# A change to a kernel

A Trainium2 kernel in Tile. Each change is traced through the code before it is run; then its result is given, and at the end why.

## The inputs

From the reference program:

~~~python
kernel_name = 'mk_gnn_resnorm_d4_gnn_r8_b444d9'
~~~

The reference program's inputs, by name, type and shape:

~~~text
x: float32 [12500, 128]
src: int32 [200000]
dst: int32 [200000]
edge_attr_32: float32 [200000, 32]
edge_attr_32_n2: float32 [200000, 32]
edge_attr_50: float32 [200000, 50]
edge_type_16: int32 [200000]
edge_weight: float32 [200000]
L0_gnn_fw1: float32 [50, 128]
L0_gnn_fb1: float32 [128]
L0_gnn_fw2: float32 [128, 128]
L0_gnn_fb2: float32 [128]
L0_gnn_aw1: float32 [128, 128]
L0_gnn_ab1: float32 [128]
L0_gnn_aw2: float32 [128, 128]
L0_gnn_ab2: float32 [128]
L0_gnn_ow1: float32 [128, 128]
L0_gnn_ob1: float32 [128]
L0_gnn_ow2: float32 [128, 128]
L0_gnn_ob2: float32 [128]
L2_gnn_W1: float32 [128, 128]
L2_gnn_b1: float32 [128]
L2_gnn_W2: float32 [128, 128]
L2_gnn_b2: float32 [128]
L3_gnn_weight: float32 [8, 128, 128]
L3_gnn_comp: float32 [16, 8]
L3_gnn_attn_w1: float32 [320, 128]
L3_gnn_attn_b1: float32 [128]
L3_gnn_attn_w2: float32 [128, 1]
L3_gnn_attn_b2: float32 [1]
L3_gnn_update: float32 [128, 128]
~~~

## The kernel

This version passes the check below. Parts that the changes do not touch are left out, as marked.

~~~python
from contextlib import ExitStack
import concourse.bass as bass
import concourse.tile as tile
from concourse import mybir
from concourse.masks import make_identity
from concourse._compat import with_exitstack
F32 = mybir.dt.float32
BF16 = mybir.dt.bfloat16
I32 = mybir.dt.int32
AF = mybir.ActivationFunctionType
OP = mybir.AluOpType
AX = mybir.AxisListType
PSUM = bass.MemoryType.PSUM
DRAM = bass.MemoryType.DRAM
P = 128
N = 12500
D = 128
E = 200000
NB = 98
NP = NB * P
NW = NP + P
GE = 512
J = GE // P
NG = -(-E // GE)
EP = NG * GE
T = NG * J
NDF = 50
AHEAD = 3
HALF = 24
K = 4
ZF = 18
AC = 64
RL = 8
# ... lines 34 to 40 stand in the diff
NBASIS = 8
DE = 32
class Consts:
    def __init__(self, nc, pool):
        self.ident = pool.tile([P, P], F32, name="ident")
        make_identity(nc, self.ident)
        self.row = pool.tile([P, P], F32, name="row")
        nc.gpsimd.iota(self.row, pattern=[[1, P]], base=0, channel_multiplier=0,
                       allow_small_or_imprecise_dtypes=True)
# ... lines 50 to 56 stand in the diff
        self.eps = pool.tile([P, 1], F32, name="eps")
        nc.vector.memset(self.eps, EPS)
        self.zero = pool.tile([P, 1], F32, name="zero_c")
        nc.vector.memset(self.zero, 0.0)
        self.before = pool.tile([P, P], BF16, name="before")
        nc.vector.tensor_scalar(self.before, self.row, self.nodes[:, 0:1], None, op0=OP.is_lt)
def bcast(ap, n, parts=P):
    return bass.AP(tensor=ap.tensor, offset=ap.offset, ap=[[0, parts], [1, n]])
def column(ap, n):
    return bass.AP(tensor=ap.tensor, offset=ap.offset, ap=[[1, n], [1, 1]])
def blocks(ap):
    return ap.rearrange("(b p) d -> p b d", p=P)
def by_partition(ap):
    return ap[:NP].rearrange("(p b) d -> p b d", p=P)
def groups_of(n, step):
    return [(a, min(step, n - a)) for a in range(0, n, step)]
def load_const(nc, pool, ap, shape, name, queue=None):
    t = pool.tile(shape, F32, name=name)
    (queue or nc.sync).dma_start(t, ap)
    return t
def most_node(g):
    return N * ((g + AHEAD) * GE / E) ** 2
def last_group_of(b):
    g = 0
    while most_node(g + 1) < P * b - 0.5:
        g += 1
    return g
def least_group_of(b):
    return min(NG - 1, -(-int(E * (P * b / N) ** 0.5) // GE) + AHEAD)
def dense_plan():
    def degree(e):
        return E * E / (2 * N * max(e, 1))
    def columns(c):
        for k in (4, 2, 1, 0):
            inner, edges = (HW - 1) * degree((c + max(k, 1)) * P), k * P or P // 2
# ... lines 92 to 95 left out
    for _ in range(HBATCHES):
        first, units = c * P, []
        while (k := columns(c)) is not None:
            e = c * P + (0 if k else P // 2)
            if N * (e * e - first * first) / E ** 2 + 4.5 * (e - first) ** 0.5 / degree(e) + 1 > HS - HW:
# ... lines 101 to 115 left out
HK = HB * HS // P
HBLOCKS = int(N * (HC * P / E) ** 2 - 20) // P
class Edges:
    def __init__(self, tc, c, i, pool):
        self.nc, self.c, self.i = tc.nc, c, i
        self.at = pool.tile([P, T], I32, name="at")
        self.drel = pool.tile([P, T], F32, name="drel")
        self.base = pool.tile([1, NG], I32, name="base")
        self.fits = pool.tile([1, 1], I32, name="fits")
        self.dense_at = pool.tile([P, HC], F32, name="dense_at")
        self.dense_key = pool.tile([P, HC], F32, name="dense_key")
        self.dense_lo = pool.tile([P, HC], F32, name="dense_lo")
        self.dense_w = pool.tile([P, HC], F32, name="dense_w")
        self.dense_base = pool.tile([1, UNITS], I32, name="dense_base")
        self.dense_off = pool.tile([1, UNITS], I32, name="dense_off")
    def load_more(self, pool, queue):
        self.w = pool.tile([P, T], F32, name="wgt")
        queue.dma_start(self.w, self.i["w_c"])
        self.rel = pool.tile([P, T], I32, name="rel")
        queue.dma_start(self.rel, self.i["rel_c"])
    def steps(self, wk, ps):
        nc, c, i = self.nc, self.c, self.i
        def one(tag):
            return wk.tile([P, 1], F32, name=tag, tag=tag)
        def by_group(tag):
            return ps.tile([P, NG], F32, name=tag, tag=tag)
        src = wk.tile([P, T], I32, name="src_in")
        dst = wk.tile([P, T], I32, name="dst_in")
        over = wk.tile([P, T], F32, name="over")
        fits_f = wk.tile([1, 1], F32, name="fits_f")
        nc.sync.dma_start(dst, i["dst_c"])
        nc.sync.dma_start(self.base, i["dst_r"][:, 0:1].rearrange("g o -> o g"))
        flat = i["dst_r"].rearrange("g e -> (g e)")
        for k, a, n, u, m in KINDS:
            of = flat[a * P:(a + n) * P].rearrange("(u e) -> u e", u=m)[:, 0:1]
            nc.sync.dma_start(self.dense_base[:, u:u + m], of.rearrange("u o -> o u"))
        nc.sync.dma_start(src, i["src_c"])
        nc.sync.dma_start(self.dense_w, i["w_c"][:, :HC])
        late = wk.tile([1, NG], F32, name="late")
        nc.gpsimd.iota(late, pattern=[[1, NG]], base=AHEAD, channel_multiplier=0,
                       allow_small_or_imprecise_dtypes=True)
# ... lines 157 to 169 stand in the diff
        of_half = wk.tile([1, HC, 2], F32, name="of_half")
        of_batch = wk.tile([1, UNITS], F32, name="of_batch")
        for k, a, n, u, m in KINDS:
            nc.vector.tensor_copy(of_half[:, a:a + n, :].rearrange("o c h -> o (c h)").rearrange("o (u k) -> o u k", u=m),
                                  first[:, u:u + m, None].to_broadcast([1, m, 2 * n // m]))
        half = wk.tile([1, 2, P], F32, name="half")
        nc.vector.memset(half, 0.0)
        for h in range(2):
            nc.vector.memset(half[:, h, h * (P // 2):(h + 1) * (P // 2)], 1.0)
        pu = by_group("pu")[:, :HC]
        for h in range(2):
            nc.tensor.matmul(pu, half[:, h, :], of_half[:, :, h], start=h == 0, stop=h == 1)
        yield
        for batch in DENSE:
            a = UNIT[batch[0][0]]
            n = sum(1 if k else 2 for _, k in batch)
            nc.vector.tensor_copy(of_batch[:, a:a + n], first[:, a:a + 1].to_broadcast([1, n]))
        nc.vector.tensor_tensor(of_batch, first, of_batch, op=OP.subtract)
        nc.vector.tensor_copy(self.dense_off, of_batch)
        far, near = wk.tile([1, 1], F32, name="far"), wk.tile([1, 1], F32, name="near")
        nc.vector.tensor_reduce(far, of_batch, axis=AX.X, op=OP.max)
        nc.vector.tensor_reduce(near, of_batch, axis=AX.X, op=OP.min)
        nc.vector.tensor_scalar(far, far, float(HS - HW), None, op0=OP.is_le)
        nc.vector.scalar_tensor_tensor(far, near, 0.0, far, op0=OP.is_ge, op1=OP.mult)
        yield
        nc.vector.tensor_tensor(self.drel.rearrange("p (g j) -> p g j", j=J),
                                dst.rearrange("p (g j) -> p g j", j=J),
                                pb[:, :, None].to_broadcast([P, NG, J]), op=OP.subtract)
        yield
        most, least, good = one("most"), one("least"), one("good")
        nc.vector.tensor_reduce(most, self.drel, axis=AX.X, op=OP.max)
        yield
        whole, rest = E // P, E % P
        nc.vector.tensor_reduce(least, self.drel[:, :whole], axis=AX.X, op=OP.min)
# ... lines 204 to 207 left out
        nc.vector.tensor_tensor(over.rearrange("p (g j) -> p g j", j=J),
                                self.drel.rearrange("p (g j) -> p g j", j=J),
                                px[:, :, None].to_broadcast([P, NG, J]), op=OP.subtract)
# ... lines 211 to 221 left out
        pg = by_group("pb")
        nc.tensor.matmul(pg[0:1, 0:1], good, c.ones[:, 0:1], start=True, stop=True)
# ... lines 224 to 231 left out
        nc.vector.scalar_tensor_tensor(self.at, src, float(NB), hi, op0=OP.mult, op1=OP.add)
# ... lines 233 to 235 left out
        nc.vector.scalar_tensor_tensor(late, late, N * (GE / E) ** 2, base, op0=OP.mult, op1=OP.is_ge)
# ... lines 237 to 239 left out
        nc.vector.scalar_tensor_tensor(few, base[:, gs:gs + 1], P * HALF - 0.5, few, op0=OP.is_ge, op1=OP.mult)
        nc.vector.scalar_tensor_tensor(few, base[:, GH:GH + 1], P * HBLOCKS - 0.5, few, op0=OP.is_ge, op1=OP.mult)
# ... lines 242 to 244 left out
def gather(nc, pool, table, idx, name="xg"):
# ... lines 246 to 251 left out
def one_hot(nc, c, pool, at, dtype, width=P, name="oh"):
    oh = pool.tile([P, J, width], dtype, name=name)
# ... lines 254 to 265 left out
class Sums:
    def __init__(self, nc, pool, tag, one_bank=False):
        self.nc, self.pool, self.tag, self.n, self.one_bank = nc, pool, tag, 0, one_bank
        self.bank = pool.tile([P, 4, P], F32, name="pa", tag=tag, bufs=1) if one_bank else None
    def of(self, x, oh):
        if self.n % 4 == 0 and not self.one_bank:
            self.bank = self.pool.tile([P, 4, P], F32, name="pa", tag=self.tag)
        pa = self.bank[:, self.n % 4, :]
        self.n += 1
        for j in range(J):
            self.nc.tensor.matmul(pa, x[:, j, :], oh[:, j, :], start=j == 0, stop=j == J - 1)
        return pa
class Bases:
    def __init__(self, engine, row, name, most=NP - 1):
        self.engine, self.row, self.name, self.most, self.of, self.n = engine, row, name, most, {}, 0
# ... lines 281 to 290 left out
def add_window(nc, acc, pa, bases, g, width=P):
    to = acc[:, bass.ds(bases[g], width)]
    nc.vector.tensor_add(to, to, pa)
# ... lines 294 to 304 left out
    nc.vector.tensor_tensor(to, off, at, op=OP.add)
# ... lines 306 to 312 left out
def fill_zero(zero, acc, queue, part=None):
    flat = acc.rearrange("(p r) d -> p (r d)", p=P)
    step = NW // ZF
    for k in range(ZF) if part is None else (part,):
        queue.dma_start(flat[:, k * step:(k + 1) * step], zero)
# ... lines 318 to 346 left out
def kernel_body(ctx: ExitStack, tc: tile.TileContext, i, out):
    nc = tc.nc
    consts = ctx.enter_context(tc.tile_pool(name="consts", bufs=1))
    dram = ctx.enter_context(tc.tile_pool(name="dram", bufs=1, space=DRAM))
# ... lines 351 to 359 left out
    counts, weights = (dram.tile([HBATCHES * P, NB * HS], F32, name=f"dense_{n}") for n in ("counts", "weights"))
# ... lines 361 to 390 left out
    xp = ctx.enter_context(tc.tile_pool(name="xp", bufs=1))
# ... lines 392 to 462 left out
    with tc.manual_schedule(), tc.tile_pool(name="n0", bufs=3) as wk, tc.tile_pool(name="prep", bufs=1) as fp, \
            tc.tile_pool(name="prep_ps", bufs=1, space=PSUM) as eps, tc.tile_pool(name="n0p", bufs=2, space=PSUM) as ps:
# ... lines 465 to 467 left out
    def finish_steps(last_step, first, apart, lowest=0, apart_from=0, ready=0):
        at, free, early = {}, first, list(range(apart_from))
        for b in reversed(range(apart_from, NB)):
            last = NG - 1 - max(lowest, last_group_of(b)) + last_step
            while early and max(free, ready) + apart <= last:
                free = at[early.pop()] = max(free, ready)
                free += apart
            free = at[b] = max(free, last)
            free += apart
        for b in reversed(early):
            at[b] = free = max(free, ready)
            free += apart
        return at
    class Blocks:
        def __init__(self, starts):
            self.todo = {}
            self.starts = starts
        def stage(self, after, f):
            for b, s in self.starts.items():
                self.todo.setdefault(s + after, []).append((f, b))
        def run(self, s):
            for f, b in self.todo.pop(s, ()):
                f(b)
        @property
        def end(self):
            return max(self.todo, default=-1)
    def moments(pool, xb):
        st = pool.tile([P, 6], F32, name="st", tag="st")
        nc.vector.bn_stats(st, xb)
        mv = pool.tile([P, 2], F32, name="mv", tag="mv")
        nc.vector.bn_aggr(mv, st)
        return mv
    def root(pool, mv):
        rs = pool.tile([P, 1], F32, name="rs", tag="rs")
        nc.scalar.activation(rs, mv[:, 1:2], AF.Sqrt, bias=c.eps)
        return rs
    def normed(pool, xb, mv, rs):
        nc.vector.reciprocal(rs, rs)
        off = pool.tile([P, 1], F32, name="off1", tag="off1")
        nc.vector.scalar_tensor_tensor(off, mv[:, 0:1], -1.0, rs, op0=OP.mult, op1=OP.mult)
# ... lines 508 to 522 stand in the diff
        return table.rearrange("(b p) f -> p b f", p=P)[:, r * HB:(r + 1) * HB, h * HS:(h + n) * HS]
    def layers_0_and_1(wk, small, dn, ps):
        low_groups = least_group_of(HALF)
        low_blocks = -(-int(most_node(low_groups - 1) + P + 1) // P)
        dense = dn.tile([P, NB, HS], F32, name="dense", tag="dense", bufs=1)
        nc.vector.memset(dense, 0.0)
        zero = acc[:, :NW // ZF]
        nc.sync.dma_start(upper[NP:], zero[:, :D])
        fill = [(a, k) for a in sums for k in range(ZF)]
        fixed = ps.tile([P, 4, P], F32, name="fixed", tag="fixed", bufs=1)
        before = fixed[:, 3, :]
        nc.vector.tensor_copy(before, c.before)
        group_sums = Sums(nc, ps, "pa", one_bank=True)
        first_bases = Bases(nc.vector, ed.base, "first")
        def big(tag, bufs=3, dtype=F32, shape=None):
            return wk.tile(shape or [P, J, P], dtype, name=tag, tag=tag, bufs=bufs)
# ... lines 539 to 551 stand in the diff
        def b_add(b):
            xb = x[:, b, :]
            nc.vector.scalar_tensor_tensor(xb, xb, 2.0, fixed[:, 1, :], op0=OP.mult, op1=OP.add)
            nc.vector.tensor_add(xb, xb, w.ob2)
            bst[b]["mv"] = moments(small, xb)
        def b_root(b):
            bst[b]["rs"] = root(small, bst[b]["mv"])
        def b_norm(b):
            normed(small, x[:, b, :], bst[b].pop("mv"), bst[b].pop("rs"))
        def b_store(b):
            if b >= HALF:
                nc.sync.dma_start(row_block(upper, b), x[:, b, :])
            if b < low_blocks:
                nc.sync.dma_start(row_block(lower, b), x[:, b, :])
        for after, f in ((11, b_store), (8, b_norm), (7, b_root), (6, b_add), (4, b_out), (3, b_silu),
                         (1, b_hidden), (0, b_copy)):
            blk.stage(after, f)
        deg_row = acc[0:1, :]
        win_bases = Bases(nc.sync, ed.base, "second")
        deg_bases = Bases(nc.vector, ed.base, "degree")
        comp = small.tile([NBASIS, NREL], F32, name="comp", tag="comp", bufs=1)
        nc.scalar.dma_start(comp, i["L3_gnn_compT"])
# ... lines 574 to 580 stand in the diff
            nc.sync.dma_start(t[:, :n], i["src_c"][:, q * SC:q * SC + n])
            f = small.tile([P, SC], F32, name="src_f", tag="src_f", bufs=2)
            nc.scalar.copy(f[:, :n], t[:, :n])
            srcs[q] = f
        L1 = NG + 1
        dts, hs, xgs, ms, ohs, phs, pws, pas = ({} for _ in range(8))
        rows, wins, pairs, pasts, tos, pcs, cnts, pms, msgs, rel = ({} for _ in range(10))
        s = 0
        todo = DenseSteps(dn, ps, dense, fixed, L1 + 10, blk.end + 4)
        while s < L1 + NG - GH + 10 or s <= blk.end or s <= todo.end:
            def group(stage, start=0):
                g = NG - 1 - (s - start - stage)
                return g if (GH if start else 0) <= g < NG else None
            if (n := s - 6) in range(0, NB, 7):
                load_x(NB - 7 - n, 7)
            if (g := group(0)) is not None:
                dts[g] = big("dt")[:NDF].rearrange("p j e -> p (j e)")
                nc.sync.dma_start(dts[g], i["dfT"][:, g * GE:(g + 1) * GE])
                if s > 20 and fill:
                    a, k = fill.pop(0)
                    fill_zero(zero, a, nc.sync, k)
            if (g := group(3)) is not None:
                hs[g] = big("h").rearrange("p j e -> p (j e)")
                nc.scalar.activation(hs[g], phs.pop(g), AF.Silu, bias=w.fb1)
                xgs[g] = gather(nc, gp, tables[0], ed.at[:, cols(g)])
            if (g := group(5)) is not None:
                pw = pws[g] = ps.tile([P, J, D], F32, name="pw", tag="pw", bufs=3)
                nc.tensor.matmul(pw, w.ones3, w.fb2, start=True, stop=False)
                h = hs.pop(g)
                for j in range(J):
                    nc.tensor.matmul(pw[:, j, :], h[:, j * P:(j + 1) * P], w.fw2, start=False, stop=j == J - 1)
            if (g := group(8)) is not None:
                pas[g] = group_sums.of(ms.pop(g), ohs.pop(g))
            if (g := group(7)) is not None:
# ... lines 615 to 621 left out
            if (g := group(11)) is not None:
                add_window(nc, acc, pas.pop(g), first_bases, g)
# ... lines 624 to 632 left out
            if (g := group(2, L1)) is not None:
                if s <= NG + 6:
                    pair = dn.tile([P, 2, J, P], BF16, name="dense_hi", tag="dense_hi", bufs=4)
# ... lines 636 to 638 left out
                k = g * J % SC
                one_hots_on_act(pair, rows.pop(g), ed.drel[:, cols(g)], srcs[g * J // SC][:, k:k + J])
                pasts[g] = small.tile([P, J], F32, name="past", tag="past")
                nc.scalar.activation(pasts[g], ed.at[:, cols(g)], AF.Identity, bias=c.nodes[:, NB:NB + 1], scale=-1.0)
            if (g := group(0, L1)) is not None:
# ... lines 644 to 648 left out
                if g * J // SC not in srcs:
                    sources(g * J // SC)
# ... lines 651 to 665 left out
            if (g := group(7, L1)) is not None:
                msg = gp.tile([P, J, D], F32, name="xg", tag="xg")
                nc.scalar.copy(msg, pms.pop(g))
                msgs[g] = msg
            if (g := group(8, L1)) is not None:
                scatter_add(nc, sums, tos.pop(g), msgs.pop(g), (NG - 1 - g) * J)
            t = s - L1
            if t in relation_at:
                k = relation_at[t]
                rel[k] = wt = big("dt", shape=[NBASIS, 512])
                nc.scalar.dma_start(wt, bases_of[:, k * 512:(k + 1) * 512])
            if t - 2 in relation_at:
                k = relation_at[t - 2]
                wt = rel[k]
                rel[k] = pr = ps.tile([NREL, 512], F32, name="pw", tag="pw", bufs=3)
                nc.tensor.matmul(pr, comp, wt, start=True, stop=True)
            if t - 3 in relation_at:
                k = relation_at[t - 3]
                wr = big("h", shape=[NREL, 512])
                nc.scalar.copy(wr, rel.pop(k))
                nc.scalar.dma_start(wrel_d[:, k * 512:(k + 1) * 512], wr)
            todo.give(s, deg_row)
            blk.run(s)
            s += 1
        for a, k in fill:
            fill_zero(zero, a, nc.sync, k)
        nc.sync.dma_start(deg_d, deg_row)
    class DenseSteps:
        def __init__(self, dn, ps, dense, fixed, first_weights, first_products):
            self.dn, self.ps, self.dense, self.fixed = dn, ps, dense, fixed
            self.key = dn.tile([P, NB * HW], F32, name="dense_row", tag="dense_row", bufs=1)
            nc.gpsimd.iota(self.key, pattern=[[1, NB * HW]], base=0, channel_multiplier=0,
                           allow_small_or_imprecise_dtypes=True)
            self.offs = Bases(nc.vector, ed.dense_off, "dense_off", HS - HW)
            self.degs = Bases(nc.vector, ed.dense_base, "dense_deg")
            self.rows = Bases(nc.sync, ed.dense_base, "dense_win")
# ... lines 702 to 708 stand in the diff
                        n = 2 if k + 1 < len(units) and units[k][1] * units[k + 1][1] and \
                            units[k][1] + units[k + 1][1] <= 4 else 1
                        s = int(t)
                        for u in units[k:k + n]:
                            self.later(self.given, s, self.make, kind, u)
                            self.later(self.given, s + 1, self.multiply, kind, u)
# ... lines 715 to 722 stand in the diff
                start = first_products + r * (NB + 8)
                self.later(self.given, start - 3, self.load_rows, r)
                for k, h in enumerate(reversed(range(NB))):
                    if h % 2:
                        self.later(self.given, start + k, self.load, r, h - 1)
                    self.later(self.taken, start + k + 3, self.line_up, h)
                    self.later(self.given, start + k + 3, self.turn, h)
                    self.later(self.taken, start + k + 4, self.copy, h)
                    self.later(self.given, start + k + 5, self.product, h)
                    self.later(self.taken, start + k + 6, self.add_rows, h)
            self.end = max(max(self.taken), max(self.given))
        def later(self, when, s, f, *args):
            when.setdefault(s, []).append((f, args))
        def take(self, s):
            for f, args in self.taken.pop(s, ()):
                f(*args)
        def give(self, s, deg_row):
            self.deg_row = deg_row
            for f, args in sorted(self.given.pop(s, ()), key=lambda fa: fa[0] == self.make):
                f(*args)
        def tile(self, tag, n, dtype, bufs=4):
            t = self.dn.tile([P, n * (4 // mybir.dt.size(dtype))], dtype, name=tag, tag=tag, bufs=bufs)
            return t[:, :n]
        def make(self, kind, unit):
            c0, n = unit
            n = n or 1
            dtype = F32 if kind else BF16
            made = self.made[c0] = []
            for col in range(c0, c0 + n):
                lo = self.tile("dense_lo", P, dtype)
                hi = self.tile("dense_hi", J * P, dtype)[:, :NB * HW]
                if kind:
                    nc.vector.tensor_scalar(lo, c.row, ed.dense_lo[:, col:col + 1], None, op0=OP.is_equal)
                    nc.vector.tensor_scalar(hi, self.key, ed.dense_key[:, col:col + 1], ed.dense_w[:, col:col + 1],
                                            op0=OP.is_equal, op1=OP.mult)
                else:
                    for to, of, at in ((lo, c.row, ed.dense_lo), (hi, self.key, ed.dense_key)):
                        nc.scalar.activation(to, of, AF.Abs, bias=at[:, col:col + 1], scale=-1.0)
                        nc.scalar.activation(to, to, AF.Relu, bias=c.ones[:, 0:1], scale=-1.0)
                made.append((lo, hi))
            if kind:
                ones = self.ones[c0] = self.dn.tile([P, J, HW], BF16, name="dense_one", tag="dense_one", bufs=4)
                for j in range(n):
                    nc.vector.tensor_scalar(ones[:, j, :], c.row[:, :HW], ed.dense_at[:, c0 + j:c0 + j + 1], None,
                                            op0=OP.is_equal)
        def multiply(self, kind, unit):
            c0, n = unit
            made, ones, out = self.made.pop(c0), self.ones.pop(c0, None), self.sums.setdefault(c0, [])
            for part in (slice(0, P),) if n else (slice(0, P // 2), slice(P // 2, P)):
                pk = self.ps.tile([P, J * P], F32, name="du", tag="du", bufs=2)
                for j, (lo, hi) in enumerate(made):
                    nc.tensor.matmul(pk[:, :NB * HW], lo[part], hi[part], start=j == 0, stop=j == len(made) - 1)
                if kind:
                    for j in range(len(made)):
                        nc.tensor.matmul(pk[0:1, NB * HW:NB * HW + HW], c.one_b[part], ones[part, j, :],
                                         start=j == 0, stop=j == len(made) - 1)
                out.append(pk)
        def add(self, kind, unit):
            c0, n = unit
            for u, pk in enumerate(self.sums.pop(c0), UNIT[c0]):
                to = self.dense[:, :, bass.ds(self.offs[u], HW)]
                nc.vector.tensor_tensor(to, to, pk[:, :NB * HW].rearrange("p (h n) -> p h n", n=HW), op=OP.add)
                if kind:
                    add_window(nc, self.deg_row, pk[0:1, NB * HW:NB * HW + HW], self.degs, u, HW)
        def store(self, kind, b):
            nc.sync.dma_start((weights if kind else counts)[b * P:(b + 1) * P, :],
                              self.dense.rearrange("p h n -> p (h n)"))
        def clear(self, k):
            half = self.dense.rearrange("p h n -> p (h n)")[:, k * NB * HS // 2:(k + 1) * NB * HS // 2]
            nc.scalar.copy(half, c.zero.to_broadcast([P, NB * HS // 2]))
        def load_rows(self, r):
            self.nodes = self.dn.tile([P, HK, D], F32, name="dense_x", tag="dense_x", bufs=1)
            for b, units in enumerate(DENSE[r * HB:(r + 1) * HB]):
                k = b * HS % P
                nc.sync.dma_start(self.nodes[k:k + HS, b * HS // P, :],
                                  lower[bass.ds(self.rows[UNIT[units[0][0]]], HS), :])
        def load(self, r, h):
# ... lines 800 to 806 stand in the diff
        def turn(self, h):
            line = self.line.pop(h).rearrange("p b n -> p (b n)")
            pt = self.turned[h] = self.ps.tile([P, HK, P], F32, name="pa", tag="pa", bufs=1)
            for k in range(HK):
                nc.tensor.transpose(pt[:, k, :], line[:, k * P:(k + 1) * P], c.ident)
        def copy(self, h):
            self.at[h] = self.dn.tile([P, HK, P], F32, name="dense_t", tag="dense_t")
            nc.scalar.copy(self.at[h], self.turned.pop(h))
        def product(self, h):
            at = self.at.pop(h)
            po = self.out[h] = self.fixed[:, h % 2, :]
            for k in range(HK):
                nc.tensor.matmul(po, at[:, k, :], self.nodes[:, k, :], start=k == 0, stop=k == HK - 1)
        def add_rows(self, h):
            nc.vector.tensor_add(x[:, h, :], x[:, h, :], self.out.pop(h))
    def one_hots_on_act(pair, row, at, src):
        for j in range(J):
            nc.scalar.activation(pair[:, 0, j, :], c.row, AF.Abs, bias=at[:, j:j + 1], scale=-1.0)
        for j in range(J):
            nc.scalar.activation(pair[:, 1, j, :], row[:, j, :], AF.Abs, bias=src[:, j:j + 1], scale=-1.0)
        flat = pair.rearrange("p a j e -> p (a j e)")
        nc.scalar.activation(flat, flat, AF.Relu, bias=c.ones[:, 0:1], scale=-1.0)
    def twins_by_group(small, ahead, eq, before, past, at):
        nc.vector.tensor_tensor(ahead, eq, before[:, None, :].to_broadcast([P, J, P]), op=OP.mult)
        n = small.tile([P, J], F32, name="n_ahead", tag="n_ahead")
        nc.vector.tensor_reduce(n, ahead, axis=AX.X, op=OP.add)
        nc.vector.scalar_tensor_tensor(n, n, 0.0, past, op0=OP.is_gt, op1=OP.mult)
        to = small.tile([P, J], I32, name="to", tag="to", bufs=9)
        nc.vector.tensor_tensor(to, n, at, op=OP.add)
        return to
    def nodes_1(wk, small, ps):
        parts = groups_of(NB - 4, 4) + [(NB - 4, 2), (NB - 2, 1), (NB - 1, 1)]
        clear = groups_of(NW, -(-NW // len(parts)))
        loaded, mvs, rss = {}, {}, {}
        def load(q):
# ... lines 842 to 848 left out
        for s in range(len(parts) + 3):
# ... lines 850 to 879 left out
            for a, n in clear[s:s + 1]:
                nc.scalar.activation(acc[0:1, a:a + n], acc[0:1, a:a + n], AF.Identity, scale=0.0)
    def layers_2_and_3(wk, kp, small, ps):
        def const(ap, shape, name):
            return load_const(nc, kp, ap, shape, name, nc.scalar)
        ed.load_more(kp, nc.scalar)
# ... lines 886 to 888 left out
        wrel = kp.tile([P, NREL, D], F32, name="wrel")
# ... lines 890 to 893 left out
        def part(tag, bufs=1):
# ... lines 895 to 898 left out
        blk = Blocks(finish_steps(7, 0, 3, GH, HBLOCKS, ROUNDS * (NB + HB) + 2))
        bst = {b: {} for b in range(NB)}
        into = rel_table.rearrange("(p b r) d -> b p r d", r=NREL, p=P)
        def b_turn(b):
            t = bst[b]
# ... lines 904 to 906 left out
        def b_turned(b):
            t = bst[b]
            t["xt"] = part("xt")
            nc.scalar.copy(t["xt"], nodes[:, 0, :])
        def b_parts(b):
            t = bst[b]
# ... lines 913 to 915 left out
        def b_out(b):
            t = bst[b]
            nc.tensor.matmul(nodes[:, 1, :], t.pop("a"), w1, start=True, stop=False)
            nc.tensor.matmul(nodes[:, 1, :], t.pop("m"), w2, start=False, stop=True)
        def b_leak(b):
            t = bst[b]
# ... lines 922 to 926 left out
        def b_root(b):
            bst[b]["rs"] = root(small, bst[b]["mv"])
        def b_norm(b):
            normed(small, x[:, b, :], bst[b].pop("mv"), bst[b].pop("rs"))
        def b_again(b):
            nc.tensor.transpose(nodes[:, 2, :], x[:, b, :], c.ident)
            nc.sync.dma_start(row_block(table3, b), x[:, b, :])
            bst[b]["deg"] = part("deg", 2)
            nc.sync.dma_start(bst[b]["deg"], deg_d[:, b * P:(b + 1) * P].to_broadcast([P, P]))
        def b_turned_again(b):
            t = bst[b]
            t["x3"] = part("x3")
            nc.scalar.copy(t["x3"], nodes[:, 2, :])
        def b_relations(b, r):
            t = bst[b]
# ... lines 942 to 946 left out
        def b_rows(b, r):
            t = bst[b]
# ... lines 949 to 954 left out
        for after, f in ((12, lambda b: b_rows(b, 8)), (11, lambda b: b_rows(b, 0)),
                         (11, lambda b: b_relations(b, 8)), (10, lambda b: b_relations(b, 0)),
                         (9, b_turned_again), (8, b_again), (7, b_norm), (6, b_root), (5, b_leak), (3, b_out),
                         (2, b_parts), (1, b_turned), (0, b_turn)):
            blk.stage(after, f)
        third, group_sums = Bases(nc.vector, ed.base, "third"), Sums(nc, ps, "pa")
        rows_done = T
        def relation_rows(until):
            nonlocal rows_done
# ... lines 964 to 966 left out
        dense_sums = [ps.tile([P, HB, HS], F32, name=f"dense_sums{r}", tag=f"dense_sums{r}", bufs=1)
# ... lines 968 to 971 left out
        def load_dense(queue=nc.sync):
# ... lines 973 to 975 left out
            t = wk.tile([P, HB, 2, HS], F32, name="dense_w_in", tag="dense_w_in", bufs=3)
# ... lines 977 to 979 left out
        def dense_step(s):
# ... lines 981 to 987 left out
            elif 0 <= (b := s - len(turns) - 2) < HBATCHES:
                add_window(nc, acc, dense_sums[b // HB][:, b % HB, :], dense_rows, UNIT[DENSE[b][0][0]], HS)
        ohs, xgs, pas = {}, {}, {}
        s = 0
        while s < NG - GH + 7 or s <= blk.end:
# ... lines 993 to 995 left out
            if (g := group(0)) is not None:
                xgs[g] = gather(nc, gp, tables[2], ed.at[:, cols(g)])
                ohs[g] = one_hot_weighted(nc, c, buffer("oh", 5), ed.drel[:, cols(g)], ed.w[:, cols(g)])
            if (g := group(2)) is not None:
                pas[g] = group_sums.of(xgs.pop(g), ohs.pop(g))
            if (g := group(6)) is not None:
                add_window(nc, acc, pas.pop(g), third, g)
# ... lines 1003 to 1010 left out
        alpha = kp.tile([P, NREL], F32, name="alpha")
        attention_of_relations(kp, small, nodes, alpha)
# ... lines 1013 to 1032 left out
        for after, f in ((6, c_store), (5, c_norm), (4, c_root), (3, c_add), (1, c_turn), (0, c_copy)):
            blk.stage(after, f)
        fourth, group_sums = Bases(nc.vector, ed.base, "fourth"), Sums(nc, ps, "pa")
        att_done = T
        def attention(until):
            nonlocal att_done
# ... lines 1039 to 1047 left out
        while s < NG + 7 or s <= blk.end:
# ... lines 1049 to 1051 left out
            if (g := group(0)) is not None:
                xgs[g] = gather(nc, gp, rel_table, ed.at[:, cols(g)])
# ... lines 1054 to 1057 left out
            if (g := group(2)) is not None:
                pas[g] = group_sums.of(xgs.pop(g), ohs.pop(g))
            if (g := group(6)) is not None:
                add_window(nc, acc, pas.pop(g), fourth, g)
            blk.run(s)
            s += 1
    def attention_of_relations(kp, small, pn, alpha):
# ... lines 1065 to 1072 left out
        wa = load_const(nc, kp, aw1[0:D, :], [D, D], "wa", nc.scalar)
        wb = load_const(nc, kp, aw1[D:2 * D, :], [D, D], "wb", nc.scalar)
        wc = load_const(nc, kp, aw1[2 * D:, :], [2 * DE, D], "wc", nc.scalar)
        ba = load_const(nc, kp, column(i["L3_gnn_attn_b1"], D), [P, 1], "ba", nc.scalar)
        wv = load_const(nc, kp, i["L3_gnn_attn_w2"], [D, 1], "wv", nc.scalar)
        bv = load_const(nc, kp, bcast(i["L3_gnn_attn_b2"], 1, NREL), [NREL, 1], "bv", nc.scalar)
# ... lines 1079 to 1097 left out
    def filters(ps, wk, dt, h_name="h"):
# ... lines 1099 to 1109 left out
    def filtered(ps, wk, h, xg):
        pw = filter_rows(ps, h)
        m = wk.tile([P, J, D], F32, name="m")
        nc.vector.tensor_mul(m, pw, xg)
        return m
    def any_order(message, keys, key, accs, rows=None):
        with tc.tile_pool(name="gl", bufs=2) as ld, tc.tile_pool(name="gw", bufs=2) as wk, \
                tc.tile_pool(name="gps", bufs=1, space=PSUM) as ps, tc.For_i(0, NG, 1) as it:
# ... lines 1118 to 1134 left out
        at = wk.tile([P, J], I32, name=f"at_{name}")
        nc.vector.tensor_copy(at, idx[:, bass.ds(it * J, J)])
        return gather(nc, wk, table, at, name)
    def weighted(it, wk, xg, weight):
# ... lines 1139 to 1141 left out
        nc.vector.tensor_tensor(m, xg, ww[:, :, None].to_broadcast([P, J, D]), op=OP.mult)
        return m
    def collect(accs):
        with tc.tile_pool(name="kl", bufs=2) as ld, tc.tile_pool(name="kps", bufs=2, space=PSUM) as ps:
# ... lines 1146 to 1163 left out
    def layer0_any():
        with tc.tile_pool(name="gz", bufs=1) as zp:
# ... lines 1166 to 1169 left out
        def message(it, ld, wk, ps):
            dt = ld.tile([NDF, GE], F32, name="dt")
            nc.sync.dma_start(dt, i["dfT"][:, bass.ds(it * GE, GE)])
            return filtered(ps, wk, filters(ps, wk, dt), rows_of(it, wk, tables[0], ed.at, "xg"))
        with tc.tile_pool(name="dk", bufs=1) as kp:
            any_order(message, i["dst_r"], load_dst(kp), general[0])
        collect(general[0])
    def layer1_any():
        with tc.tile_pool(name="dk", bufs=1) as kp:
            dst = load_dst(kp)
            def message(it, ld, wk, ps):
                return rows_of(it, wk, tables[1], dst, "xg")
            src = kp.tile([P, T], I32, name="src")
            nc.sync.dma_start(src, i["src_c"])
            any_order(message, i["src_r"], src, sums, ed.at)
        with tc.tile_pool(name="wr", bufs=2) as wk, tc.tile_pool(name="wrp", bufs=2, space=PSUM) as ps:
# ... lines 1186 to 1188 left out
    def layer2_any():
        def message(it, ld, wk, ps):
            return weighted(it, wk, rows_of(it, wk, tables[2], ed.at, "xg"), ed.w)
        with tc.tile_pool(name="dk", bufs=1) as kp:
            any_order(message, i["dst_r"], load_dst(kp), general[1])
        collect(general[1])
        with tc.tile_pool(name="qw", bufs=1) as wk, tc.tile_pool(name="qh", bufs=3) as hot, tc.tile_pool(name="qps", bufs=1, space=PSUM) as ps:
# ... lines 1196 to 1203 left out
            pd = ps.tile([P, NB], F32, name="pd")
# ... lines 1205 to 1211 left out
    def layer3_any(row_of, alpha):
        def message(it, ld, wk, ps):
            return weighted(it, wk, rows_of(it, wk, rel_table, row_of, "xg"), weight)
        with tc.tile_pool(name="dk", bufs=1) as kp:
            weight = kp.tile([P, T], F32, name="att")
            for a in range(0, T, AC):
                t = attention_any(kp, alpha, a)
                n = min(AC, T - a)
                nc.vector.tensor_copy(weight[:, a:a + n], t[:, :n])
            any_order(message, i["dst_r"], load_dst(kp), general[2])
        collect(general[2])
    def nodes0():
        with tc.tile_pool(name="m0", bufs=3) as wk, tc.tile_pool(name="m0s", bufs=1) as sp, \
                tc.tile_pool(name="m0p", bufs=2, space=PSUM) as ps:
# ... lines 1226 to 1234 left out
    def nodes1():
        with tc.tile_pool(name="m1", bufs=3) as wk, tc.tile_pool(name="m1s", bufs=1) as sp:
# ... lines 1237 to 1248 left out
    def nodes2(alpha):
        with tc.tile_pool(name="m2", bufs=2) as wk, tc.tile_pool(name="m2s", bufs=1) as sp, \
                tc.tile_pool(name="m2p", bufs=1, space=PSUM) as ps:
# ... lines 1252 to 1334 left out
            pb = ps.tile([P, NREL], F32, name="pv")
            nc.tensor.matmul(pb, al.to_broadcast([NREL, P]), c.ident[:NREL, :NREL], start=True, stop=True)
            nc.vector.tensor_copy(alpha, pb)
# ... lines 1338 to 1347 left out
    def nodes3():
        with tc.tile_pool(name="m3s", bufs=1) as sp, tc.tile_pool(name="m3p", bufs=3, space=PSUM) as ps:
            norm = Norm(tc, c, x, sp, "norm3")
            for b0, n in groups_of(NB, 4):
                pt = ps.tile([P, 4, D], F32, name="pt")
                for b in range(n):
                    nc.tensor.transpose(pt[:, b, :], acc_of(b0, n)[:, b, :], c.ident)
                xs = x[:, b0:b0 + n, :]
                nc.vector.scalar_tensor_tensor(xs, pt[:, :n], 0.0, xs, op0=OP.max, op1=OP.add)
                norm.blocks(b0, n)
                whole = min(n, N // P - b0)
                nc.sync.dma_start(blocks(out[b0 * P:(b0 + whole) * P, :]), x[:, b0:b0 + whole, :])
                if whole < n:
                    nc.sync.dma_start(out[N // P * P:N, :], x[:N % P, N // P, :])
    def any_edges():
        with tc.tile_pool(name="gf", bufs=1) as fp:
            ed.load_more(fp, nc.sync)
            w.deg = fp.tile([P, NB], F32, name="deg")
            for b0, n in groups_of(NB, 14):
                load_x(b0, n)
            any_layers()
    def any_layers():
        layer0_any()
        nodes0()
        nc.vector.memset(acc, 0.0)
        layer1_any()
        nodes1()
        layer2_any()
        with tc.tile_pool(name="at", bufs=1) as ap:
            alpha = ap.tile([P, NREL], F32, name="alpha")
            row_of = ap.tile([P, T], I32, name="row_of")
            nc.vector.scalar_tensor_tensor(row_of, ed.at, float(NREL), ed.rel, op0=OP.mult, op1=OP.add)
            nodes2(alpha)
            layer3_any(row_of, alpha)
# ... lines 1382 to 1389 stand in the diff
          "L0_gnn_fw1", "L0_gnn_fb1", "L0_gnn_fw2", "L0_gnn_fb2", "L0_gnn_aw1", "L0_gnn_ab1", "L0_gnn_aw2",
          "L0_gnn_ab2", "L0_gnn_ow1", "L0_gnn_ob1", "L0_gnn_ow2", "L0_gnn_ob2", "L2_gnn_b1",
          "L2_gnn_b2", "L3_gnn_weight", "L3_gnn_attn_w1", "L3_gnn_attn_b1",
          "L3_gnn_attn_w2", "L3_gnn_attn_b2", "L3_gnn_update"]
_TURNED = ["L2_gnn_W1", "L2_gnn_W2", "L3_gnn_comp"]
def laid_out(inputs):
    import numpy as np
    def padded(a, n, fill):
        return np.concatenate([a, np.full((n - a.shape[0],) + a.shape[1:], fill, a.dtype)])
    def columns(a):
        return a.reshape(NG, J, P).transpose(2, 0, 1).reshape(P, T)
    a = {n: np.asarray(v) for n, v in inputs.items()}
    out = {n: a[n] for n in _AS_IS}
    out |= {n + "T": a[n].T for n in _TURNED}
    x = padded(a["x"], NP, 0)
    out["x"] = x.reshape(NB, P, D).transpose(1, 0, 2).reshape(P, NB * D)
    out["xT"] = x.T
    out["dfT"] = padded(a["edge_attr_50"], EP, 0).T
    src = padded(a["src"], EP, NP - 1)
    out["src_c"], out["src_r"] = columns(src), src.reshape(NG, GE)
    out["dst_c"] = columns(padded(a["dst"], EP, -1))
    out["dst_r"] = padded(a["dst"], EP, NP - 1).reshape(NG, GE)
    out["rel_c"] = columns(padded(a["edge_type_16"], EP, 0))
    out["w_c"] = columns(padded(a["edge_weight"], EP, 0))
    return {n: np.ascontiguousarray(v) for n, v in out.items()}
def kernel(**inputs):
    import concourse.bacc as bacc
    from concourse.bass_utils import run_bass_kernel_spmd
    nc = bacc.Bacc("TRN2", target_bir_lowering=False, num_devices=1)
    arrays, args = {}, {}
    for name, a in laid_out(inputs).items():
        arrays[f"in_{name}"] = a
        args[name] = nc.dram_tensor(f"in_{name}", a.shape, mybir.dt.from_np(a.dtype),
                                    kind="ExternalInput").ap()
    out = nc.dram_tensor("out", (N, D), F32, kind="ExternalOutput").ap()
# ... lines 1425 to 1428 left out
~~~

## The check

Each version is built for the chip and then run in the instruction-level simulator with its race detector on. The run must end, and the outputs must be finite and agree with the reference within bounds. A version can fail by a data race, a semaphore race, a deadlock, NaN or inf, wrong values, a read of memory that it has not written, or a refusal by the build. The simulator fills memory that was never written with NaN and refuses most reads of bytes that still belong to an earlier tile. Tile gives a tile its slot at its first write; tiles of one tag take their slots in the order in which the code first writes them, while other ready work may be reordered; a deadlock over slots is found when the kernel is built.

## Change 1, to the kernel above

~~~diff
--- before.py
+++ after.py
@@ -34,7 +34,7 @@
 EPS = 1e-5
 HW = 5
 HS = 32
-HB = 12
+HB = 16
 ROUNDS = 2
 HBATCHES = HB * ROUNDS
 NREL = 16
@@ -50,7 +50,7 @@
         self.nodes = pool.tile([P, NB + 1], F32, name="nodes")
         nc.gpsimd.iota(self.nodes, pattern=[[P, NB + 1]], base=0, channel_multiplier=1,
                        allow_small_or_imprecise_dtypes=True)
-        self.ones = pool.tile([P, P], F32, name="ones")
+        self.ones = pool.tile([P, 1], F32, name="ones")
         nc.vector.memset(self.ones, 1.0)
         self.one_b = pool.tile([P, 1], BF16, name="one_b")
         nc.vector.memset(self.one_b, 1.0)
@@ -157,13 +157,15 @@
         yield
         base = wk.tile([1, NG], F32, name="base_f")
         nc.vector.tensor_copy(base, self.base)
+        ones = wk.tile([1, P], F32, name="ones_row")
+        nc.vector.memset(ones, 1.0)
         pb = by_group("pb")
-        nc.tensor.matmul(pb, c.ones[0:1, :], base, start=True, stop=True)
+        nc.tensor.matmul(pb, ones, base, start=True, stop=True)
         step = wk.tile([1, NG], F32, name="step")
         nc.vector.memset(step, float(P))
         nc.vector.tensor_tensor(step[:, :NG - 1], base[:, 1:], base[:, :NG - 1], op=OP.subtract)
         px = by_group("px")
-        nc.tensor.matmul(px, c.ones[0:1, :], step, start=True, stop=True)
+        nc.tensor.matmul(px, ones, step, start=True, stop=True)
         yield
         first = wk.tile([1, UNITS], F32, name="first_f")
         nc.vector.tensor_copy(first, self.dense_base)
@@ -508,15 +510,17 @@
         nc.scalar.activation(xb, xb, AF.Identity, bias=off, scale=rs)
     def row_block(table, b):
         return table[b * P:(b + 1) * P, :]
+    gp = None
     def windows():
+        nonlocal gp
         with tc.manual_schedule():
-            with tc.tile_pool(name="pa", bufs=3) as wk, tc.tile_pool(name="pas", bufs=4) as small, \
+            with tc.tile_pool(name="xg", bufs=6) as gp, tc.tile_pool(name="pa", bufs=3) as wk, tc.tile_pool(name="pas", bufs=4) as small, \
                     tc.tile_pool(name="pd", bufs=2) as dn, tc.tile_pool(name="pps", bufs=2, space=PSUM) as ps:
                 layers_0_and_1(wk, small, dn, ps)
             with tc.tile_pool(name="pn", bufs=4) as wk, tc.tile_pool(name="pns", bufs=4) as small, \
                     tc.tile_pool(name="pnps", bufs=3, space=PSUM) as ps:
                 nodes_1(wk, small, ps)
-            with tc.tile_pool(name="pb", bufs=2) as wk, tc.tile_pool(name="pbk", bufs=1) as kp, \
+            with tc.tile_pool(name="xg", bufs=7) as gp, tc.tile_pool(name="pb", bufs=2) as wk, tc.tile_pool(name="pbk", bufs=1) as kp, \
                     tc.tile_pool(name="pbs", bufs=4) as small, tc.tile_pool(name="pbps", bufs=2, space=PSUM) as ps:
                 layers_2_and_3(wk, kp, small, ps)
     def dense_part(table, r, h, n):
@@ -539,13 +543,13 @@
         blk = Blocks(finish_steps(12, 0, 3))
         bst = {b: {} for b in range(NB)}
         def b_copy(b):
-            t = bst[b]["a"] = small.tile([P, P], F32, name="a", tag="a", bufs=2)
+            t = bst[b]["a"] = small.tile([P, P], F32, name="a", tag="a", bufs=1)
             nc.vector.tensor_copy(t, acc[:, b * P:(b + 1) * P])
             nc.vector.memset(acc[:, b * P:(b + 1) * P], 0.0)
         def b_hidden(b):
             nc.tensor.matmul(fixed[:, 0, :], w.ow1, bst[b].pop("a"), start=True, stop=True)
         def b_silu(b):
-            h = bst[b]["h"] = small.tile([P, P], F32, name="hb", tag="hb", bufs=2)
+            h = bst[b]["h"] = small.tile([P, P], F32, name="hb", tag="hb", bufs=1)
             nc.scalar.activation(h, fixed[:, 0, :], AF.Silu, bias=w.ob1)
         def b_out(b):
             nc.tensor.matmul(fixed[:, 1, :], bst[b].pop("h"), w.ow2, start=True, stop=True)
@@ -574,7 +578,7 @@
         bases_of = i["L3_gnn_weight"].rearrange("b d o -> b (d o)")
         relation_at = {14 + 3 * k: k for k in range(D * D // 512)}
         srcs = {}
-        SC = 64
+        SC = 16
         def sources(q):
             n = min(SC, T - q * SC)
             t = small.tile([P, SC], I32, name="src_i", tag="src_i", bufs=2)
@@ -702,7 +706,7 @@
             self.taken, self.given = {}, {}
             self.made, self.sums, self.ones = {}, {}, {}
             self.chunk, self.line, self.turned, self.at, self.out = {}, {}, {}, {}, {}
-            for kind, t, apart, rate in ((0, 8.0, 4, 1.68), (1, first_weights, 3, 1.2)):
+            for kind, t, apart, rate in ((0, 8.0, 3, 1.32), (1, first_weights, 2, 1.0)):
                 for b, units in enumerate(DENSE):
                     k = 0
                     while k < len(units):
@@ -715,8 +719,8 @@
                             self.later(self.taken, s + 2, self.add, kind, u)
                         k += n
                         t += rate
-                    self.later(self.given, s + 3, self.store, kind, b)
-                    self.later(self.taken, s + apart + 1, self.clear, 0)
+                    self.later(self.given, s + 2, self.store, kind, b)
+                    self.later(self.taken, s + 4, self.clear, 0)
                     self.later(self.taken, s + apart + 2, self.clear, 1)
                     t = s + 1 + apart
             for r in range(ROUNDS):
@@ -800,7 +804,7 @@
             self.chunk[h // 2] = self.dn.tile([P, HB, 2, HS], F32, name="dense_in", tag="dense_in")
             nc.sync.dma_start(self.chunk[h // 2].rearrange("p b h n -> p b (h n)"), dense_part(counts, r, h, 2))
         def line_up(self, h):
-            self.line[h] = self.dn.tile([P, HB, HS], F32, name="dense_line", tag="dense_line")
+            self.line[h] = self.dn.tile([P, HB, HS], F32, name="dense_line", tag="dense_line", bufs=1)
             nc.scalar.copy(self.line[h], self.chunk[h // 2][:, :, h % 2, :])
             if h % 2 == 0:
                 self.chunk.pop(h // 2)
@@ -1382,8 +1386,7 @@
         nodes3()
     fits = nc.values_load(ed.fits[0:1, 0:1], min_val=0, max_val=1)
     with tc.If(fits > 0) as arm:
-        with tc.tile_pool(name="xg", bufs=7) as gp:
-            windows()
+        windows()
     with arm.Else():
         any_edges()
 _AS_IS = ["edge_attr_32", "edge_attr_32_n2",
~~~

### Trace

1. The diff by hunk.
 - `HB` 12→16: `HBATCHES` 32, `HK` 4, so `DENSE`, `HC`, `UNITS`, `HBLOCKS`, `GH`, `counts`/`weights`, `dense_x`, `dense_in`, `dense_line`, `dense_t`, the `pa` tile of `turn`, `dense_sums` and `dense_w_in` change.
 - `c.ones` [P,P]→[P,1]; a new `ones_row` [1,P] in `steps` feeds two matmuls.
 - `gp` moves into `windows()`: pool `xg` with 6 slots for layers 0 and 1, 7 for layers 2 and 3.
 - `a` and `hb` go to one slot.
 - `SC` 64→16.
 - Dense schedule: apart 4/3→3/2, rate 1.68/1.2→1.32/1.0, store at s+3→s+2, clear 0 at s+4.
 - `dense_line` goes to one slot.
 - The `with` line of the `xg` pool leaves the text of the `If` arm, which now only calls `windows()`.

2. Shapes from `HB`. 16*32 = 512. `turn` allocates [P,4,P] F32 = 2048 bytes, exactly one bank, in tag `pa`, whose other tile is the [P,4,P] of `Sums`. Its loop runs k = 0..3, slicing `line` at 0..511, which is all of it. `load_rows`: b=0 gives partition 0, slot 0; b=7 gives 96, slot 1; b=15 gives 96, slot 3. All 128 partitions and all 4 slots of `nodes` are written. `product` sums k=0..3 with start at k=0 in `fixed[:, h % 2, :]`. Its start clears written-bits of the whole bank (the PSUM page of the Trainium skill), but no other group in `fixed` is open at that time, and `before` in column block 3 is data only. `dense_sums` [P,16,32] is also 2048 bytes, one bank each as before.

3. Does `HC` outgrow `by_group("pu")[:, :HC]`, which has NG=391 columns? Batch limit: 3.125e-7*(e²-first²) + 4.5*sqrt(e-first)/degree(e) + 1 ≤ 27, degree(e)=1.6e6/e. First batch: e near 8500 covers about 23 nodes. Near e=40000, a width of 896 edges covers about 22.4 nodes, and the second term adds 3.4. At about 23.5 nodes per batch, 32 batches cover about 751 nodes, e near 49000, or 383 columns, of which `HC` keeps 380. Passing 391 needs over 24.4 nodes on average, which the second term and the column rounding forbid. The slice holds, though the unit rule is partly left out.

4. `c.ones`. Printed readers: `bias=c.ones[:, 0:1]` three times, the rhs `c.ones[:, 0:1]` for `good`, and the two matmuls now given `ones`. `ones_row` is memset before the first matmul; lhsT [1,128] with rhs [1,391] gives [128,391], K=1 on partition 0. The generator yields after `px`, with no later reader. Uses in omitted lines cannot be seen.

5. Scope of `gp`. `gp = None` stands in `tile_gnn_kernel`, and `nonlocal gp` makes each `as gp` bind that cell, which `layers_0_and_1` and `layers_2_and_3` read when called. `any_edges` does not print a use of `gp`. `nodes_1` is called with the pool closed; its printed lines use none.

6. Is `take` before `give` in one step? The store now sits at the same s+2 as the last `add`. `line_up` is in `taken` at start+k+3 and `turn`, which pops `line[h]`, in `given` at the same step. So `take` must come first, and `add` at s+2 precedes `store` at s+2. The stored block is complete.

7. Clears against the next batch. Kind 0: last unit s, store s+2, clear 0 at s+4, clear 1 at s+5; next t = s+4, make s+4, multiply s+5, add s+6. Kind 1: clears both at s+4; next t = s+3, make s+3, multiply s+4, add s+5. Each clear follows the store and precedes the first add. The store's DMA read and the ACT write overlap on `dense`, a tracked tile dependency.

8. Slots at rate 1.0. Step s+1 gives multiply(prev) and make(next); the sort key puts `make` last, so the four `dense_hi` and `dense_lo` slots are read before refill. A pair holds at most 4 columns. `du`: at s+2, `add` (taken) empties both slots before multiply(s+2) fills them; a k=0 unit takes two, a pair two. `dense_one` takes at most two per step of four. No cycle arises.

9. Do kind 0 and kind 1 overlap on `self.dense`? Kind 1 starts at L1+10 = 402. Kind 0: 19 units of four, 18 steps of twos, 57 steps of single columns and 129 half-column units, 223 steps. 223*1.32 = 294, plus 31 times about 2.1 is 65, plus 8: about 367. The old figures give about 365. There are tens of steps spare, which also keeps kind 0 clear of the `pair` tiles in `dense_hi` at 394..397. Kind 1 ends near 402+223+64 = 689, and the loop waits on `todo.end` anyway. `counts` is complete before `first_products`, past 410.

10. `a`, `hb`, `dense_line` with one slot. `b_copy` at s, `b_hidden` at s+1, next block at s+3 or later since `free += apart` with 3. `b_silu` at s+3, `b_out` at s+4, next `b_silu` s+6. `line_up(h)` and `turn(h)` share a step, the next `line_up` a step later. Each reader precedes the next writer.

11. `SC`=16. T=1564; g=390: q=97, n=12, k=8, columns 8..11, inside n. g=387: q=96, k=12, columns 12..15. q is loaded at stage 0 when g=4q+3, while stage 2 is at 4q+5, still q+1; q+1 ends at 4q+4. Two tiles live against `bufs=2`; q-1 comes four steps later. The arithmetic closes.

12. `xg` with 6 slots. Layer 0: gather at stage 3; if the multiply is at stage 7, which is left out, five are live. Layer 1: `msg` is made at stage 7 and scattered at 8 in the same pool. That gives two messages at once, inside six. The printed lines cannot fix layer 0's multiply stage.

13. Layers 2 and 3. `ready` = 2*(98+16)+2 = 230. If `turns` has 196 entries, the last `add_window` falls at s = 196+2+31 = 229, before the first held-back block, so the bound moved with `HB`. A false `fits` takes the general arm, still correct.

14. Space in layers 0 and 1: `dense_x` +512, `dense_in` +2048, `dense_t` +1024, `dense_line` -1024, columns and units about +1500; `xg` -2048, `ones` -480, `a` and `hb` -1024, the source tiles -768. The net is slightly negative. In layers 2 and 3 `dense_w_in` adds 3072 and the columns about 1500, with `ones` returning 480; that total cannot be formed.

15. Weighing. No certain fault was found. Remaining risks are a slot cycle on `xg` with 6, then space in layers 2 and 3. The riskiest new access is the store at s+2 beside the last add, closed by `line_up` and `turn` sharing start+k+3, which fixes take before give. The forecast is that the version should pass.

Verdict before the run: it passes the check (chance of passing: 75 in 100).

### Result

The version passed the check. It also gave the right result on a Trainium2 chip.

## Why change 1 passed

A near version deadlocked:

~~~text
DeadlockException: Deadlock detected!
Tile dense_lo_21410 (needed by I-21412, InstTensorScalarPtr from kernel.py::757) is waiting for a slot of tag 'dense_lo' (without tag= or offset=, a tile's tag is its name) of pool 'pd' (bufs=4); all of that tag's slots are held by dense_lo_21389, dense_lo_21393, dense_lo_21397, dense_lo_21401.
Tile dt_21647 (needed by I-21648, InstDMACopy from kernel.py::647) is waiting for a slot of tag 'dt' (without tag= or offset=, a tile's tag is its name) of pool 'pa' (bufs=3); all of that tag's slots are held by dt_21357, dt_21456, dt_21561.
[cut]
~~~

From that version to this one (the hunks that bear on the fault; 4 others are left out):

~~~diff
--- before.py
+++ after.py
@@ -705,5 +707,5 @@
             self.made, self.sums, self.ones = {}, {}, {}
             self.chunk, self.line, self.turned, self.at, self.out = {}, {}, {}, {}, {}
-            for kind, t, apart, rate in ((0, 8.0, 4, 1.18), (1, first_weights, 3, 0.9)):
+            for kind, t, apart, rate in ((0, 8.0, 3, 1.32), (1, first_weights, 2, 1.0)):
                 for b, units in enumerate(DENSE):
                     k = 0
~~~

A tight place is the four slots of `dense_lo` and `dense_hi`. `make` fills one of each per column at step `s`, and only `multiply` at s+1 releases them. A pass of the planning loop may hold four columns (`<= 4`), so two passes must never share a step. Since `s = int(t)` and `t += rate`, a rate of at least 1.0 guarantees that. With 1.0 and integer starts (402, then `t = s + 1 + apart`) the steps are consecutive, and the key `fa[0] == self.make` places `multiply` before the next `make`.

The near version had 0.9 for the weights: 402.0 and 402.9 both truncate to 402, so up to eight columns are made before any multiply. Its message shows this: a fifth `dense_lo` waits while four are held, and the writer is `InstTensorScalarPtr`, the Vector `tensor_scalar` of kind 1; kind 0 uses `activation` and had rate 1.18. The `dt` wait is likely a consequence of the stopped Vector stream. The message does not name the rate; no run isolates it from `apart` or from the four hunks left out, but `apart` spaces the batches and their clears and does not alter how many columns a step within a batch makes. The rule comes from the code and the message. The starting kernel's 1.2 protected it too. Nothing of the near version reaches a chip.

The trace in hindsight. The forecast was right. Step 8 decided it: `make` last, at most four columns in a pair, one pass per step at rate 1.0. It used this without stating that a rate below 1.0 breaks it, and step 15 ranked `xg` and the store as riskier. Step 4 is false in "`bias=c.ones[:, 0:1]` three times": the printed code has two, in `make` and `one_hots_on_act`. Step 12 guessed at left-out stages; steps 3, 4, 9, 13 and 14 rest partly on left-out lines or estimates. The pass settles the doubts on six `xg` slots, on space in layers 2 and 3, and on unseen readers of `c.ones`.

To carry over. When a software schedule uses `int(t)` with a fractional rate, check that the rate stays at or above one step wherever a single step can already fill every slot of a tag released one step later.
